# A change to a kernel

A Trainium2 kernel in raw Bass. Each change is traced through the code before it is run; then its result is given, and at the end why.

## The inputs

From the reference program:

~~~python
kernel_name = 'mk_decoder_postln_d2_seqx_r8_2ffb65'
~~~

The reference program's inputs, by name, type and shape:

~~~text
x: float32 [2, 256, 512]
ctx_4096: float32 [2, 512, 512]
mask_1x1xSxS2_ff0: float32 [1, 1, 256, 512]
L0_attn_wq: float32 [4096, 512]
L0_attn_wk: float32 [1024, 512]
L0_attn_wv: float32 [1024, 512]
L0_attn_wo: float32 [512, 4096]
L0_xattn_x1_scale: float32 [1]
L0_xattn_x1_zp: float32 [1]
L0_xattn_x2_scale: float32 [1]
L0_xattn_x2_zp: float32 [1]
L0_ffn_W_res: float32 [16, 512]
L0_ffn_W_pre: float32 [4, 512]
L0_ffn_W_post: float32 [4, 512]
L0_ffn_H_res_base: float32 [4, 4]
L0_ffn_H_pre_base: float32 [4]
L0_ffn_H_post_base: float32 [4]
L0_ffn_gate: float32 [1]
L0_ffn_W_branch: float32 [128, 128]
L1_attn_Wq: float32 [4096, 512]
L1_attn_Wk: float32 [1024, 512]
L1_attn_Wv: float32 [1024, 512]
L1_attn_Wo: float32 [512, 4096]
L1_attn_Wg: float32 [4096, 512]
L1_attn_Win: float32 [32, 512]
L1_attn_dt_bias: float32 [32]
L1_attn_A_log_bias: float32 [32]
L1_attn_gnorm_w: float32 [128]
L1_xattn_Wq: float32 [4096, 512]
L1_xattn_Wk: float32 [1024, 512]
L1_xattn_Wv: float32 [1024, 512]
L1_xattn_Wo: float32 [512, 4096]
L1_xattn_q_norm_w: float32 [128]
L1_xattn_k_norm_w: float32 [128]
L1_ffn_weight: float32 [512, 512]
L1_ffn_bias: float32 [512]
L1_ffn_lora_A: float32 [3, 16, 512]
L1_ffn_lora_B: float32 [3, 512, 16]
L1_ffn_lora_start_indices: int32 [4]
~~~

## The kernel

This version passes the check below. Parts that the changes do not touch are left out, as marked.

~~~python
from contextlib import ExitStack
import math
import concourse.bass as bass
from concourse import mybir
F32 = mybir.dt.float32
F32R = mybir.dt.float32r
BF16 = mybir.dt.bfloat16
I32 = mybir.dt.int32
ALU = mybir.AluOpType
ACT = mybir.ActivationFunctionType
AX = mybir.AxisListType
P = 128
B, L, D = 2, 256, 512
T = B * L
NT = T // P
KC = D // P
C = 512
CT = C // P
HD = 128
NG, GH = 8, 4
STEPS = GH * B
# ... lines 22 to 25 left out
SINK_BLOCK = 10
TAU = 0.1
STREAMS = 4
LORA, RANK = 3, 16
ROUND = 12582912.0
def decoder_kernel(nc, a, out):
    sems = {}
    with ExitStack() as ctx:
# ... lines 34 to 39 left out
        def sem(name):
            if name not in sems:
                sems[name] = ctx.enter_context(nc.semaphore(name))
            return sems[name]
        def due(value):
            return not isinstance(value, int) or value > 0
        x = sb("x", [P, NT, D])
        xT = sb("xT", [P, KC, T])
        wq = [sb(f"wq{i}", [P, KC, GH * HD]) for i in range(2)]
        wkv = [sb(f"wkv{i}", [P, KC, 2 * HD]) for i in range(2)]
        wo = [sb(f"wo{i}", [P, GH, D]) for i in range(2)]
        wg = [sb(f"wg{i}", [P, KC, GH * HD]) for i in range(2)]
        qT = [sb(f"qT{i}", [P, GH, T]) for i in range(2)]
        kT = [sb(f"kT{i}", [P, B * C]) for i in range(2)]
# ... lines 54 to 56 left out
        logit = [sb(f"logit{i}", [P, 2, C]) for i in range(2)]
        prob = [sb(f"prob{i}", [P, 2, C]) for i in range(2)]
        probT = [sb(f"probT{i}", [P, CT, L]) for i in range(2)]
        ident = sb("ident", [P, P])
# ... lines 61 to 65 left out
        rmax = [sb(f"rmax{i}", [P, 8]) for i in range(2)]
        rsum = [sb(f"rsum{i}", [P, 8]) for i in range(2)]
# ... lines 68 to 71 left out
        bank = [ctx.enter_context(nc.psum_tensor(f"bank{i}", [P, 512], F32)) for i in range(8)]
        q2 = sb("q2", [P, B * CT, D])
        quant = sb("quant", [P, 6])
        wmix = sb("wmix", [P, KC, 24])
        base = sb("base", [P, 24])
        gate = sb("gate", [P, 4])
# ... lines 78 to 101 left out
        low = sb("low", [64, T])
# ... lines 103 to 107 left out
        def groups(engine, body, count=NG):
# ... lines 109 to 121 left out
        def rope_psum_copies(eng, l, g, j, src):
            eng.wait_ge(sem(f"{l}_proj"), 5 * g + j + 1)
            if due(5 * g + j - 1):
                eng.wait_ge(sem(f"{l}_rope"), 5 * g + j - 1)
            eng.activation(tmp[j % 2][:, :], src[:, :], ACT.Copy)
            eng.activation(tmp[2 + j % 2][0:64, :], src[64:128, :], ACT.Copy)
            eng.activation(tmp[2 + j % 2][64:128, :], src[0:64, :], ACT.Copy).then_inc(sem(f"{l}_unproj"), 1)
        def rope_sin_part(eng, l, g, j):
            eng.wait_ge(sem(f"{l}_unproj"), 5 * g + j + 1)
            if due(5 * g + j - 1):
                eng.wait_ge(sem(f"{l}_rope"), 5 * g + j - 1)
            eng.tensor_tensor(halves(tmp[4 + j % 2]), halves(tmp[2 + j % 2]), per_batch(sin),
                              ALU.mult).then_inc(sem(f"{l}_sinp"), 1)
        def rope_sum(eng, l, g, j, dst):
            eng.wait_ge(sem(f"{l}_unproj"), 5 * g + j + 1)
            eng.tensor_tensor(halves(tmp[j % 2]), halves(tmp[j % 2]), per_batch(cos),
                              ALU.mult).then_inc(sem(f"{l}_cosp"), 1)
            eng.wait_ge(sem(f"{l}_cosp"), 5 * g + j + 1)
            eng.wait_ge(sem(f"{l}_sinp"), 5 * g + j + 1)
            eng.tensor_tensor(dst, tmp[j % 2][:, :], tmp[4 + j % 2][:, :],
                              ALU.add).then_inc(sem(f"{l}_rope"), 1)
        def halves(t):
            return t[:, :].rearrange("p (b l) -> p b l", b=B)
        def per_batch(t):
            return t[:, :].unsqueeze(1).broadcast_to([P, B, L])
# ... lines 147 to 151 left out
        def split(pool, high, low, t, ready):
            one = ones[:, 0:1].broadcast_to([P, t.shape[2]])
            for c in range(t.shape[1]):
                last = pool.tensor_tensor(high[:, c, :], t[:, c, :], one, ALU.mult)
            last.then_inc(sem("split"), 1)
            pool.wait_ge(sem("split"), ready - 1)
            for c in range(t.shape[1]):
                last = pool.tensor_tensor(low[:, c, :], t[:, c, :], high[:, c, :].bitcast(F32), ALU.subtract)
            last.then_inc(sem("split"), 1)
        def project_split(eng, dst, w, cols, rhs, done):
            for c in range(KC):
                last = product(eng, dst, (w[0][:, c, cols], w[1][:, c, cols]), (rhs[0][c][:, :], rhs[1][c][:, :]),
                               c == 0, c == KC - 1)
            last.then_inc(sem(done), 1)
        def out_split(eng, l, dst, t, heads, w):
            cols = slice(t * P, (t + 1) * P)
            for h in heads:
                last = product(eng, dst[:, :], (att_high[:, h, cols], att_low[:, h, cols]),
                               (w[0][:, h, :], w[1][:, h, :]), h == 0, h == GH - 1)
            if heads[-1] == GH - 1:
                last.then_inc(sem(f"{l}_out"), 1)
        def residual_add(eng, l, g, t, src):
            eng.wait_ge(sem(f"{l}_out"), 4 * g + t + 1)
            if due(4 * (g - 1) + t + 1):
                eng.wait_ge(sem(f"{l}_added"), 4 * (g - 1) + t + 1)
            eng.tensor_tensor(x[:, t, :], x[:, t, :], src[:, :], ALU.add).then_inc(sem(f"{l}_added"), 1)
        OUT_BANKS = [3, 4, 1, 0]
        def l0_load_group(sp, g, p):
            for name, dst, used, per in (("wkv", wkv, "kvdone", 1), ("wq", wq, "proj", 5), ("wo", wo, "out", 4)):
                if due(per * (g - 1)):
                    sp.wait_ge(sem(f"l0_{used}"), per * (g - 1))
                sp.dma_start(dst[p][:, :, :], a[f"l0_{name}"][bass.ds(g, 1)].rearrange("a p c n -> (a p) c n"))\
                  .then_inc(sem(f"l0_{name}{p}"), 16)
        att_high = over("att_high", [P, GH, T], "attT0")
        att_low = over("att_low", [P, GH, T], "attT1")
        wq_high = [over(f"wq_high{i}", [P, KC, GH * HD], f"wg{i}") for i in range(2)]
        wq_low = [over(f"wq_low{i}", [P, KC, GH * HD], f"wq{i}") for i in range(2)]
        wo_low = [over(f"wo_low{i}", [P, GH, D], f"wo{i}") for i in range(2)]
        l0_wo_high = over("l0_wo_high", [P, GH, D], "wg1")
        l0_wk = [over(f"l0_wk{i}", [P, KC, HD], f"kT{i}", T * 4) for i in range(2)]
        l0_xT = ([over(f"l0_xT_high{c}", [P, T], host, at) for c, (host, at) in
                  enumerate((("sig0", 0), ("sig1", 0), ("amask", 0), ("amask", C * 4)))],
# ... lines 194 to 236 stand in the diff
                    pe.matmul(dst[:, 0:P], q0, k0, start=True, stop=False)
                    pe.matmul(dst[:, 0:P], identb[:, :], causal[:, :], start=False, stop=True)
                    pe.matmul(dst[:, P:3 * P], q1, kT[p][:, b * L:(b + 1) * L], start=True, stop=False,
                              skip_group_check=True)
# ... lines 241 to 313 stand in the diff
            def value(n, p):
# ... lines 315 to 421 stand in the diff
                        dve.wait_ge(sem("l0_exp"), 8 * g + s - 1)
# ... lines 423 to 489 stand in the diff
                   .then_inc(sem("low_part"), 1)
            for c in range(KC):
                dve.wait_ge(sem("high_part"), KC + c + 1)
                dve.tensor_tensor(wq_low[0][:, c, :], wq[0][:, c, :], wq_high[0][:, c, :].bitcast(F32),
# ... lines 494 to 505 stand in the diff
            for t in range(NT + 1):
                if t < NT:
                    add(t)
                if t:
                    dve.wait_ge(sem(done), before + t)
                    dve.bn_stats(stat[:, t - 1, :], x[:, t - 1, :]).then_inc(sem("ln_stat"), 1)
        def ln_vector(dve, n):
            for t in range(NT):
                dve.wait_ge(sem("ln_stat"), 2 * NT * n + t + 1)
                dve.bn_aggr(mv[:, t, :], stat[:, t, :]).then_inc(sem("ln_stat"), 1)
            dve.wait_ge(sem("ln_stat"), 2 * NT * (n + 1))
            dve.tensor_scalar(lnr[:, 0, :], mv[:, :, 1], LN_EPS, None, ALU.add).then_inc(sem("ln_var"), 1)
            dve.wait_ge(sem("ln_rstd"), n + 1)
            for t in range(NT):
                dve.tensor_scalar(x[:, t, :], x[:, t, :], mv[:, t, 0:1], lnr[:, 1, t:t + 1],
                                  ALU.subtract, ALU.mult).then_inc(sem("ln_x"), 1)
# ... lines 522 to 525 left out
        def ln_tensor(pe, n):
            for t in range(NT):
                pe.wait_ge(sem("ln_x"), NT * n + t + 1)
                for c in range(KC):
                    last = pe.transpose(bank[TURN_BANKS[t]][:, c * P:(c + 1) * P], x[:, t, c * P:(c + 1) * P],
                                        ident[:, :])
                last.then_inc(sem("ln_turn"), 1)
        def ln_split(dve, n):
            for t in range(NT):
                dve.wait_ge(sem("ln_xT"), NT * n + t + 1)
                cols = slice(t * P, (t + 1) * P)
                dve.tensor_tensor(xT_low[:, :, cols],
                                  bank[TURN_BANKS[t]][:, :].rearrange("p (c t) -> p c t", c=KC),
                                  xT_high[:, :, cols].bitcast(F32), ALU.subtract).then_inc(sem("low_part"), 1)
        def ln_scalar(act, n, high=None):
            for t in range(NT):
                act.wait_ge(sem("ln_turn"), NT * n + t + 1)
                dst = xT[:, :, t * P:(t + 1) * P] if high is None else high[:, :, t * P:(t + 1) * P]
                act.activation(dst,
                               bank[TURN_BANKS[t]][:, :].rearrange("p (c t) -> p c t", c=KC), ACT.Copy)\
                   .then_inc(sem("ln_xT"), 1)
        def fake_quant(eng, t, k, done, seen=0):
            s, z, r = quant[:, 2 * k:2 * k + 1], quant[:, 2 * k + 1:2 * k + 2], quant[:, 4 + k:5 + k]
            src, dst = t if isinstance(t, tuple) else (t, t)
            for n, (a0, a1, o0, o1) in enumerate(((r, z, ALU.mult, ALU.add), (0.0, 255.0, ALU.max, ALU.min),
                                                  (ROUND, ROUND, ALU.add, ALU.subtract),
                                                  (z, s, ALU.subtract, ALU.mult))):
                if n:
                    if due(seen + n):
                        eng.wait_ge(sem(done), seen + n)
                eng.tensor_scalar(dst, src if n == 0 else dst, a0, a1, o0, o1).then_inc(sem(done), 1)
# ... lines 557 to 567 left out
        def cross_tensor(pe):
            q1 = attT[0]
            pe.wait_ge(sem("quant_c"), 4 * B * CT)
# ... lines 571 to 599 left out
        def step(dve, ins):
            tally[0] += 1
            ins.then_inc(sem("vector_step"), 1)
            dve.wait_ge(sem("vector_step"), tally[0])
# ... lines 604 to 609 left out
        def mix_vector(dve):
# ... lines 611 to 628 left out
            dve.tensor_tensor(e, pp, mb, ALU.subtract).then_inc(sem("soft_in"), 1)
            z4, t4, h4 = rows4(zlog[:, :, :]), rows4(ztmp[:, :, :]), rows4(hres[:, :, :])
            step(dve, dve.tensor_scalar(zlog[:, :, :], mix[:, :, 0:16], 1.0 / TAU, None, ALU.mult))
            for side in range(2):
                src = z4 if side == 0 else h4
# ... lines 634 to 637 left out
                dve.tensor_tensor(t4, src, wide(mx), ALU.subtract).then_inc(sem("sink_in"), 1)
                dve.wait_ge(sem("sink_exp"), side + 1)
                t_lines = t4 if side == 0 else rows4(ztmp[:, :, :], True)
                dve.tensor_reduce(vec4(zsm[:, 2, :]), t_lines, AX.X, ALU.add).then_inc(sem("sink_sum"), 1)
# ... lines 642 to 657 left out
            first = SINK_BLOCK - 1
# ... lines 659 to 679 left out
            done = [0] * NT
            def stats(t):
                dve.wait_ge(sem("mixed"), done[t])
                dve.bn_stats(stat[:, t, :], x[:, t, :]).then_inc(sem("ln_stat"), 1)
            for t in range(NT):
# ... lines 685 to 687 left out
                at = [0] * STREAMS
                for j in range(STREAMS):
# ... lines 690 to 696 left out
                    for i in range(STREAMS):
                        acci = acc[:, i * P:(i + 1) * P]
                        h = hres[:, t, i * 4 + j:i * 4 + j + 1]
                        if due(at[i]):
                            dve.wait_ge(sem("mixed"), at[i])
# ... lines 702 to 712 left out
        def sink_rounds(eng, who, r0, n, h4=None, over_rows=None, over_cols=None):
            for k in range(n):
                for side in range(2):
# ... lines 716 to 731 left out
                    eng.tensor_reduce(vec4(zsm[:, 2 + side, :]), lines, AX.X, ALU.add).then_inc(sem("norm4"), 1)
# ... lines 733 to 735 left out
                    eng.reciprocal(factor, zsm[:, 2 + side, :]).then_inc(sem("norm4"), 1)
                    eng.wait_ge(sem("norm4"), 3 * half_step + 2)
                    eng.tensor_tensor(h4, h4, wide(factor), ALU.mult).then_inc(sem("norm4"), 1)
        def sink_scalar(act):
# ... lines 740 to 742 left out
            act.activation(gate[:, 1:2], gate[:, 1:2], ACT.Exp).then_inc(sem("soft_exp"), 1)
# ... lines 744 to 787 left out
        def low_weights(eng, done, high, low, t):
            for c in range(KC):
                last = eng.tensor_tensor(low[:, c, :], t[:, c, :], high[:, c, :].bitcast(F32), ALU.subtract)
            last.then_inc(sem(done), 1)
# ... lines 792 to 810 left out
        def dt_turn(pe):
            pe.wait_ge(sem("dt_vector"), 4)
            for n in range(10):
                src, at = ((row(6), n * P), (row(5), (n - 4) * P), (row(7), (n - 8) * L))[(n >= 4) + (n >= 8)]
                last = pe.transpose(bank[5][:, n * 32:(n + 1) * 32], src[:, at:at + P], ident[0:32, 0:32])
            last.then_inc(sem("dt_turn"), 1)
        def dt_scalar(act):
# ... lines 818 to 820 left out
            for c in range(KC):
                act.activation(xT_high[:, c, :], xT[:, c, :], ACT.Copy).then_inc(sem("high_part"), 1)
# ... lines 823 to 827 left out
            for b in range(B):
                last = act.activation(row(7)[:, b * L:b * L + P], row(6)[:, b * L:b * L + P], ACT.Exp, scale=-1.0,
                                      bias=row(6)[:, b * L + P - 1:b * L + P])
# ... lines 831 to 834 left out
        def dt_vector(dve):
            dve.wait_ge(sem("dt_scalar"), 1)
            step(dve, dve.tensor_scalar(hvec[:, 3:4], hvec[:, 2:3], -1.0, None, ALU.mult))
            for c in range(KC):
                dve.wait_ge(sem("high_part"), L1_HIGH + 2 + c + 1)
                dve.tensor_tensor(l1_xT[1][c], xT[:, c, :], l1_xT[0][c].bitcast(F32), ALU.subtract)\
                   .then_inc(sem("low_part"), 1)
# ... lines 842 to 864 left out
        def l1_load_keys(sp, g, p):
            if due(g - 1):
                sp.wait_ge(sem("l1_kvdone"), g - 1)
            sp.dma_start(wkv[p][:, :, :], weights_of("l1_wkv", g)).then_inc(sem(f"l1_wkv{p}"), 16)
        def l1_load_queries(sp, g):
            if due(5 * g):
                sp.wait_ge(sem("l1_proj"), 5 * g)
            sp.dma_start(wq[0][:, :, :], weights_of("l1_wq", g)).then_inc(sem("l1_wq0"), 16)
# ... lines 873 to 876 left out
        def l1_load_outputs(sp, g):
            if due(4 * g):
                sp.wait_ge(sem("l1_out"), 4 * g)
            sp.dma_start(wo[0][:, :, :], weights_of("l1_wo", g)).then_inc(sem("l1_wo0"), 16)
# ... lines 881 to 886 left out
        def l1_load_rows(sp, g, p):
            for b in range(B):
                if due(2 * (g - 1)):
                    sp.wait_ge(sem("l1_dexp"), 2 * (g - 1))
                src = a["g_rows"][bass.ds(GH * g, GH), b * L:(b + 1) * L]
                sp.dma_start(grow(b, p), src.unsqueeze(0).broadcast_to([P, GH, L])).then_inc(sem(f"l1_rows{b}{p}"), 16)
        def l1_tensor(pe):
            def body(g, p):
# ... lines 895 to 911 left out
                def scores(b):
                    for n, (kt, qt) in enumerate(((0, 0), (0, 1), (1, 1))):
                        if due(6 * g + 3 * (b - 1) + n + 1):
                            pe.wait_ge(sem("l1_w"), 6 * g + 3 * (b - 1) + n + 1)
                        pe.matmul(bank[3 + n][:, :], kT[p][:, b * L + kt * P:b * L + (kt + 1) * P],
                                  qT[p][:, :, b * L + qt * P:b * L + (qt + 1) * P], start=True, stop=True)\
                          .then_inc(sem("l1_score"), 1)
# ... lines 919 to 935 left out
                    pe.wait_ge(sem("att_low"), L1_ATT + 4 * g + n)
# ... lines 937 to 941 left out
                    pe.wait_ge(sem("att_low"), L1_ATT + 4 * g + t + 1)
                    out_split(pe, "l1", bank[L1_OUT[t]], t, [0, 1, 2, 3], (l1_wo_high, wo_low[0]))
                pe.wait_ge(sem("split"), L0_SPLIT + 4 * g + 2)
# ... lines 945 to 948 left out
                pe.wait_ge(sem("att_low"), L1_ATT + 4 * g)
# ... lines 950 to 954 left out
                pe.wait_ge(sem("split"), L0_SPLIT + 4 * g + 3)
# ... lines 956 to 961 left out
                pe.wait_ge(sem("split"), L0_SPLIT + 4 * g + 4)
# ... lines 963 to 975 left out
                pe.wait_ge(sem("low_part"), L1_LOW + KC + g + 1)
# ... lines 977 to 985 left out
            pe.wait_ge(sem("low_part"), L1_LOW + KC)
            groups(nc.tensor, body)
        def l1_scalar(act):
            def body(g, p, last_group):
# ... lines 990 to 997 left out
                def sigmoid(t):
# ... lines 999 to 1002 left out
                    at = 3 * (4 * g + t)
# ... lines 1004 to 1016 left out
                def headed(n):
                    act.wait_ge(sem("l1_zturn"), 4 * g + n + 1)
                    if due(4 * g):
                        act.wait_ge(sem("l1_out"), 4 * g)
                    act.activation(att_high[:, :, n * P:(n + 1) * P],
                                   bank[2][:, :].rearrange("p (h t) -> p h t", h=GH), ACT.Copy,
                                   scale=dvec[:, 0:1]).then_inc(sem("l1_headed"), 1)
# ... lines 1024 to 1091 left out
        def l1_vector(dve):
            def body(g, p, last_group):
# ... lines 1094 to 1133 left out
                def rest(n):
                    dve.wait_ge(sem("l1_headed"), 4 * g + n + 1)
                    at = (slice(None), slice(None), slice(n * P, (n + 1) * P))
                    dve.scalar_tensor_tensor(att_low[at], bank[2][:, :].rearrange("p (h t) -> p h t", h=GH),
                                             dvec[:, 0:1], att_high[at].bitcast(F32), ALU.mult, ALU.subtract)\
                       .then_inc(sem("att_low"), 1)
# ... lines 1140 to 1179 left out
        KV_BANKS = [2, 7]
# ... lines 1181 to 1218 left out
        def kv_copy(act, unit):
# ... lines 1220 to 1224 left out
            src = bank[KV_BANKS[n % 2]][:, :].rearrange("p (t c) -> p t c", t=2)
# ... lines 1226 to 1259 left out
        def x_tensor(pe):
            def query(n, p, h):
                if h == 0:
                    pe.wait_ge(sem("split"), x_wq_ready(n))
# ... lines 1264 to 1287 left out
            def body(g, p, last_group):
# ... lines 1289 to 1292 left out
                def scores(s):
# ... lines 1294 to 1319 left out
                        pe.wait_ge(sem("att_low"), X_LOW + 8 * g + s - 1)
# ... lines 1321 to 1349 left out
                pe.wait_ge(sem("split"), x_wo_ready(g, last_group))
                pe.wait_ge(sem("x_scaled"), 16 * g + 16)
                pe.wait_ge(sem("att_low"), X_LOW + 8 * g + 6)
# ... lines 1353 to 1355 left out
                pe.wait_ge(sem("att_low"), X_LOW + 8 * g + 8)
# ... lines 1357 to 1401 left out
                def exps(s):
                    act.wait_ge(sem("x_max"), 8 * g + s + 1)
                    if due(16 * g + 2 * (s - 1)):
                        act.wait_ge(sem("x_turn"), 16 * g + 2 * (s - 1))
                    for c in range(2):
                        last = act.activation(prob[s % 2][:, c, :], logit[s % 2][:, c, :], ACT.Exp,
                                              bias=rmax[s % 2][:, c:c + 1], accum_out=rsum[s % 2][:, c:c + 1])
                    last.then_inc(sem("x_exp"), 1)
                def turned(s):
                    if due(8 * g + s - 1):
                        act.wait_ge(sem("x_value"), 8 * g + s - 1)
                    for half_ in range(2):
                        act.wait_ge(sem("x_turn"), 16 * g + 2 * s + half_ + 1)
                        act.activation(probT[s % 2][:, 2 * half_:2 * half_ + 2, :].rearrange("p a b -> p (a b)"),
                                       bank[5 + half_][:, :], ACT.Copy).then_inc(sem("x_turned"), 1)
                def headed(s):
                    h, b = s // B, s % B
                    if s == 0:
                        if due(4 * g):
                            act.wait_ge(sem("x_out"), 4 * g)
                    act.wait_ge(sem("x_value"), 8 * g + s + 1)
                    act.activation(att_high[:, h, b * L:(b + 1) * L], bank[VALUE_BANKS[s % 2]][:, 0:L],
                                   ACT.Copy).then_inc(sem("x_headed"), 1)
# ... lines 1425 to 1521 left out
                def normalise(s):
                    dve.wait_ge(sem("x_exp"), 8 * g + s + 1)
                    dve.reciprocal(rsum[s % 2][:, 2:4], rsum[s % 2][:, 0:2]).then_inc(sem("x_recip"), 1)
                    dve.wait_ge(sem("x_recip"), 8 * g + s + 1)
                    for c in range(2):
                        last = dve.tensor_scalar(prob[s % 2][:, c, :], prob[s % 2][:, c, :],
                                                 rsum[s % 2][:, 2 + c:3 + c], None, ALU.mult)
                    last.then_inc(sem("x_norm"), 1)
# ... lines 1530 to 1534 left out
                                      ALU.subtract).then_inc(sem("att_low"), 1)
# ... lines 1536 to 1583 left out
                pe.wait_ge(sem("low"), 2)
# ... lines 1585 to 1599 left out
                                  sel[:, b:b + 1], None, ALU.mult).then_inc(sem("low"), 1)
# ... lines 1601 to 1609 left out
            sp.dma_start(xT[:, :, :], a["xT"]).then_inc(sem("ld_xT"), 16)
# ... lines 1611 to 1617 left out
                sp.dma_start(dst, a[name].broadcast_to([P, dst.shape[1]])).then_inc(sem("ld_small"), 16)
            for dst, name in ((wmix[:, :, :], "wmix"), (branch[:, :], "branch"), (eye4[:, :], "eye4")):
                sp.dma_start(dst, a[name]).then_inc(sem("ld_small"), 16)
# ... lines 1621 to 1627 left out
            sp.wait_ge(sem("l0_score"), 8 * NG)
            sp.wait_ge(sem("l0_out"), 4 * NG)
# ... lines 1630 to 1720 left out
            pe.wait_ge(sem("low_part"), L1_LOW + KC + NG + NT)
# ... lines 1722 to 1742 left out
def kernel(**inputs):
# ... lines 1744 to 1761 left out
    key = np.where(rows < 35, 0.5, np.where(rows < 107, 1.5, 1.0)).astype(f32)
    first = np.where(rows[:P, None] >= 107, key[None, :P], f32(1.0))
# ... lines 1764 to 1811 left out
    aps["g_rows"] = nc.dram_tensor("g_rows", (NG * GH, T), mb.dt.float32, kind="Internal").ap()
# ... lines 1813 to 1818 left out
~~~

## The check

Each version is built for the chip and then run in the instruction-level simulator with its race detector on. The run must end, and the outputs must be finite and agree with the reference within bounds. A version can fail by a data race, a semaphore race, a deadlock, NaN or inf, wrong values, a read of memory that it has not written, or a refusal by the build. The simulator fills memory that was never written with NaN and refuses most reads of bytes that still belong to an earlier tile.

## Change 1, to the kernel above

~~~diff
--- before.py
+++ after.py
@@ -194,43 +194,51 @@
                  [over(f"l0_xT_low{c}", [P, T], host, C * 4)
                   for c, host in enumerate(("logit0", "logit1", "prob0", "prob1"))])
         def l0_wk_ready(n):
-            return 2 if isinstance(n, int) and n == 0 else 6 * n - 2
-        def l0_wo_ready(g, last):
-            return 46 if last else 6 * g + 8
-        L0_SPLIT = 46
+            return 2 * n + 2
+        def l0_wq_chunk(n, c):
+            return 2 * KC * (n - 1) + c + 1
+        def l0_wo_chunk(g, c, last):
+            return KC * (2 * g + (0 if last else 1)) + c + 1
+        L0_SPLIT = 2 * NG
+        L0_LATE = [3, 4]
+        def l0_step(p, s):
+            return (p, s // GH, s % GH) if s >= 0 else (1 - p, 1, STEPS + s - GH)
         def l0_tensor(pe):
-            def loads(n, p):
-                return 8 * (n - p) + 16
-            def key(n, p):
+            def key(n, freed):
                 pe.wait_ge(sem("split"), l0_wk_ready(n))
-                if due(5 * n):
-                    pe.wait_ge(sem("l0_unproj"), 5 * n)
-                project_split(pe, bank[0][:, :], l0_wk, slice(0, HD), l0_xT, "l0_proj")
-            def value(n, p):
-                pe.wait_ge(sem(f"l0_wkv{p}"), loads(n, p))
-                if due(8 * (n - 1)):
-                    pe.wait_ge(sem("l0_headed"), 8 * (n - 1))
-                for t in range(NT):
+                if freed:
+                    pe.wait_ge(sem(freed[0]), freed[1])
+                project_split(pe, bank[1][:, :], l0_wk, slice(0, HD), l0_xT, "l0_proj")
+            def value(n, p, tiles):
+                if tiles[0] == 0:
+                    pe.wait_ge(sem(f"l0_wkv{p}"), 8 * (n - p) + 16)
+                    if due(5 * n - 1):
+                        pe.wait_ge(sem("l0_unproj"), 5 * n - 1)
+                for t in tiles:
                     for c in range(KC):
-                        last = pe.matmul(bank[2][:, t * P:(t + 1) * P], xT[:, c, t * P:(t + 1) * P],
+                        last = pe.matmul(bank[6][:, t * P:(t + 1) * P], xT[:, c, t * P:(t + 1) * P],
                                          wkv[p][:, c, HD:2 * HD], start=(c == 0), stop=(c == KC - 1))
-                last.then_inc(sem("l0_kvdone"), 1)
-            def query(n, p, h):
-                if isinstance(n, int) and n == 0:
-                    pe.wait_ge(sem("low_part"), 2 * KC)
-                else:
-                    pe.wait_ge(sem("split"), 6 * n)
-                if due(5 * n + h):
-                    pe.wait_ge(sem("l0_unproj"), 5 * n + h)
-                project_split(pe, bank[(h + 1) % 2][:, :], (wq_high[0], wq_low[p]),
-                              slice(h * HD, (h + 1) * HD), l0_xT, "l0_proj")
+                if tiles[-1] == NT - 1:
+                    last.then_inc(sem("l0_kvdone"), 1)
+            def query(n, p, h, dst, freed):
+                if h == 0:
+                    if isinstance(n, int) and n == 0:
+                        pe.wait_ge(sem("low_part"), 2 * KC)
+                    else:
+                        pe.wait_ge(sem("l0_split"), l0_wq_chunk(n, KC - 1))
+                if freed:
+                    pe.wait_ge(sem(freed[0]), freed[1])
+                project_split(pe, dst[:, :], (wq_high[0], wq_low[p]), slice(h * HD, (h + 1) * HD), l0_xT, "l0_proj")
             def body(g, p, last):
+                n = g + 1
+                first = isinstance(g, int) and g == 0
                 def scores(s):
-                    h, b = s // B, s % B
+                    b, h = s // GH, s % GH
                     dst = bank[3 + s % 2]
                     if due(8 * g + s - 1):
                         pe.wait_ge(sem("l0_scaled"), 8 * g + s - 1)
-                    pe.wait_ge(sem("l0_rope"), 5 * g + 2 + h)
+                    if b == 0:
+                        pe.wait_ge(sem("l0_rope"), 5 * g + 2 + h)
                     k0 = kT[p][:, b * L:b * L + P]
                     q0 = qT[p][:, h, b * L:b * L + P]
                     q1 = qT[p][:, h, b * L + P:(b + 1) * L]
@@ -241,73 +249,82 @@
                     pe.matmul(dst[:, 2 * P:3 * P], identb[:, :], causal[:, :], start=False, stop=True,
                               skip_group_check=True).then_inc(sem("l0_score"), 1)
                 def turn_probs(s):
-                    dst = bank[5 + s % 2]
                     pe.wait_ge(sem("l0_norm"), 8 * g + s + 1)
-                    if due(8 * g + s - 1):
-                        pe.wait_ge(sem("l0_turned"), 8 * g + s - 1)
+                    if due(8 * g + s):
+                        pe.wait_ge(sem("l0_turned"), 8 * g + s)
                     src = prob[s % 2][:, 0, :]
                     for at in (0, P, 2 * P):
-                        done = pe.transpose(dst[:, at:at + P], src[:, at:at + P], ident[:, :])
+                        done = pe.transpose(bank[5][:, at:at + P], src[:, at:at + P], ident[:, :])
                     done.then_inc(sem("l0_turn"), 1)
                 def values(s):
-                    h, b = s // B, s % B
+                    at, b, h = l0_step(p, s)
                     dst = bank[7 if s % 2 == 0 else 2]
                     pe.wait_ge(sem("l0_turned"), 8 * g + s + 1)
-                    pe.wait_ge(sem("l0_v"), g + 1 if last else g + 2)
+                    if s == 0:
+                        pe.wait_ge(sem("l0_v"), g + 1)
                     if due(8 * g + s - 1):
                         pe.wait_ge(sem("att_low"), 8 * g + s - 1)
                     pt = probT[s % 2][:, :, :].rearrange("p a b -> p (a b)")
-                    pe.matmul(dst[:, 0:L], v[p][:, 2 * b, :], pt[:, 0:L], start=True, stop=False,
+                    pe.matmul(dst[:, 0:L], v[at][:, 2 * b, :], pt[:, 0:L], start=True, stop=False,
                               skip_group_check=True)
-                    pe.matmul(dst[:, P:L], v[p][:, 2 * b + 1, :], pt[:, L:L + P], start=False, stop=True,
+                    pe.matmul(dst[:, P:L], v[at][:, 2 * b + 1, :], pt[:, L:L + P], start=False, stop=True,
                               skip_group_check=True).then_inc(sem("l0_value"), 1)
-                def pair(step, h):
-                    step(B * h)
-                    step(B * h + 1)
-                n = None if last else g + 1
-                if due(4 * g):
-                    pe.wait_ge(sem("l0_added"), 4 * g)
-                pair(scores, 0)
-                if not last:
-                    key(n, 1 - p)
-                pair(turn_probs, 0)
-                pair(scores, 1)
-                if not last:
-                    value(n, 1 - p)
-                pair(values, 0)
-                pair(turn_probs, 1)
-                pair(scores, 2)
-                if not last:
-                    query(n, 1 - p, 0)
-                pair(values, 1)
-                if not last:
-                    query(n, 1 - p, 1)
-                pair(turn_probs, 2)
-                pair(scores, 3)
-                if not last:
-                    query(n, 1 - p, 2)
-                pair(values, 2)
-                if not last:
-                    query(n, 1 - p, 3)
-                pair(turn_probs, 3)
-                w = (l0_wo_high, wo_low[p])
-                pe.wait_ge(sem("split"), l0_wo_ready(g, last))
-                pe.wait_ge(sem("l0_scaled"), 8 * g + 8)
-                pe.wait_ge(sem("att_low"), 8 * g + 6)
-                out_split(pe, "l0", bank[3], 0, [0, 1, 2], w)
-                pair(values, 3)
-                out_split(pe, "l0", bank[4], 1, [0, 1, 2], w)
-                pe.wait_ge(sem("att_low"), 8 * g + 8)
-                out_split(pe, "l0", bank[3], 0, [3], w)
-                out_split(pe, "l0", bank[4], 1, [3], w)
-                pe.wait_ge(sem("l0_unproj"), 5 * (g + 2) if not last else 5 * NG)
-                out_split(pe, "l0", bank[1], 2, [0, 1, 2, 3], w)
-                out_split(pe, "l0", bank[0], 3, [0, 1, 2, 3], w)
+                def out_early(t):
+                    pe.wait_ge(sem("l0_split"), l0_wo_chunk(g, KC - 1, last))
+                    pe.wait_ge(sem("att_low"), 8 * g + 4)
+                    if last:
+                        pe.wait_ge(sem("l0_added"), 4 * g - t)
+                    else:
+                        pe.wait_ge(sem("l0_unproj"), 5 * n + t + 2)
+                    out_split(pe, "l0", bank[t], t, [0, 1, 2, 3], (l0_wo_high, wo_low[p]))
+                def out_late(t):
+                    pe.wait_ge(sem("att_low"), 8 * g)
+                    if t == 2:
+                        pe.wait_ge(sem("l0_added"), 4 * g - 2)
+                    else:
+                        pe.wait_ge(sem("l0_unproj"), 5 * g + 5)
+                    out_split(pe, "l0", bank[3 - t], t, [0, 1, 2, 3], (l0_wo_high, wo_low[1 - p]))
+                for s in range(STEPS):
+                    scores(s)
+                    if s or not first:
+                        turn_probs(s - 1)
+                    if s == 0:
+                        query(g, p, 3, bank[0], ("l0_unproj", 2) if first else ("l0_added", 4 * g - 3))
+                    if s in (1, 2) and not first:
+                        out_late(s + 1)
+                    if not last:
+                        if s == 3:
+                            key(n, ("l0_unproj", 3) if first else ("l0_added", 4 * g - 1))
+                        if s == 4:
+                            query(n, 1 - p, 0, bank[0], ("l0_unproj", 5) if first else ("l0_added", 4 * g))
+                        if s == 5:
+                            query(n, 1 - p, 1, bank[1], ("l0_unproj", 5 * n + 1))
+                        if 2 <= s <= 5:
+                            value(n, 1 - p, (s - 2,))
+                    if s >= 6:
+                        out_early(s - 6)
+                    if s or not first:
+                        values(s - 1)
+                    if s == 7 and not last:
+                        query(n, 1 - p, 2, bank[6], ("l0_v", n + 1))
+                if last:
+                    w = (l0_wo_high, wo_low[p])
+                    turn_probs(7)
+                    pe.wait_ge(sem("l0_scaled"), 8 * g + 8)
+                    pe.wait_ge(sem("att_low"), 8 * g + 7)
+                    out_split(pe, "l0", bank[L0_LATE[0]], 2, [0, 1, 2], w)
+                    values(7)
+                    out_split(pe, "l0", bank[L0_LATE[1]], 3, [0, 1, 2], w)
+                    pe.wait_ge(sem("att_low"), 8 * g + 8)
+                    out_split(pe, "l0", bank[L0_LATE[0]], 2, [3], w)
+                    out_split(pe, "l0", bank[L0_LATE[1]], 3, [3], w)
+            pe.wait_ge(sem("ld_xT"), 2 * 16)
+            value(0, 0, (0, 1, 2, 3))
             pe.wait_ge(sem("low_part"), KC)
-            key(0, 0)
-            value(0, 0)
-            for h in range(GH):
-                query(0, 0, h)
+            key(0, None)
+            query(0, 0, 0, bank[0], None)
+            query(0, 0, 1, bank[1], ("l0_unproj", 1))
+            query(0, 0, 2, bank[6], ("l0_v", 1))
             pe.wait_ge(sem("ld_const"), 6 * 16)
             piped_groups(nc.tensor, body)
         def l0_scalar(act):
@@ -315,107 +332,118 @@
                 act.wait_ge(sem("l0_kvdone"), n + 1)
                 if due(8 * (n - 1)):
                     act.wait_ge(sem("l0_value"), 8 * (n - 1))
-                act.activation(v[p][:, 0:NT, :].rearrange("p a b -> p (a b)"), bank[2][:, :], ACT.Copy)\
+                act.activation(v[p][:, 0:NT, :].rearrange("p a b -> p (a b)"), bank[6][:, :], ACT.Copy)\
                    .then_inc(sem("l0_v"), 1)
             def body(g, p, last):
+                n = g + 1
+                first = isinstance(g, int) and g == 0
                 def exps(s):
                     act.wait_ge(sem("l0_max"), 8 * g + s + 1)
                     if due(8 * g + s - 1):
                         act.wait_ge(sem("l0_turn"), 8 * g + s - 1)
-                    for n, (at, to) in enumerate(((0, P), (P, 3 * P))):
+                    for m, (at, to) in enumerate(((0, P), (P, 3 * P))):
                         done = act.activation(prob[s % 2][:, 0, at:to], logit[s % 2][:, 0, at:to], ACT.Exp,
-                                              bias=rmax[s % 2][:, n:n + 1],
-                                              accum_out=rsum[s % 2][:, n:n + 1])
+                                              bias=rmax[s % 2][:, m:m + 1],
+                                              accum_out=rsum[s % 2][:, m:m + 1])
                     done.then_inc(sem("l0_exp"), 1)
                 def turned(s):
                     act.wait_ge(sem("l0_turn"), 8 * g + s + 1)
                     if due(8 * g + s - 1):
                         act.wait_ge(sem("l0_value"), 8 * g + s - 1)
                     act.activation(probT[s % 2][:, :, :].rearrange("p a b -> p (a b)")[:, 0:3 * P],
-                                   bank[5 + s % 2][:, 0:3 * P], ACT.Copy).then_inc(sem("l0_turned"), 1)
+                                   bank[5][:, 0:3 * P], ACT.Copy).then_inc(sem("l0_turned"), 1)
                 def headed(s):
-                    h, b = s // B, s % B
+                    at, b, h = l0_step(p, s)
+                    if s >= 0 and h == 0:
+                        if due(4 * g - 2 + 2 * b):
+                            act.wait_ge(sem("l0_out"), 4 * g - 2 + 2 * b)
                     act.wait_ge(sem("l0_value"), 8 * g + s + 1)
                     act.activation(att_high[:, h, b * L:(b + 1) * L], bank[7 if s % 2 == 0 else 2][:, 0:L],
                                    ACT.Copy).then_inc(sem("l0_headed"), 1)
-                def pair(step, h):
-                    step(B * h)
-                    step(B * h + 1)
-                n = None if last else g + 1
-                pair(exps, 0)
-                if not last:
-                    rope_psum_copies(act, "l0", n, 0, bank[0])
-                pair(turned, 0)
-                pair(exps, 1)
-                if not last:
-                    value(n, 1 - p)
-                if due(4 * g):
-                    act.wait_ge(sem("l0_out"), 4 * g)
-                pair(headed, 0)
-                pair(turned, 1)
-                pair(exps, 2)
-                if not last:
-                    rope_psum_copies(act, "l0", n, 1, bank[1])
-                pair(headed, 1)
-                if not last:
-                    rope_psum_copies(act, "l0", n, 2, bank[0])
-                pair(turned, 2)
-                pair(exps, 3)
-                if not last:
-                    rope_psum_copies(act, "l0", n, 3, bank[1])
-                pair(headed, 2)
-                if not last:
-                    rope_psum_copies(act, "l0", n, 4, bank[0])
-                pair(turned, 3)
-                pair(headed, 3)
+                def query_weights(chunks):
+                    act.wait_ge(sem(f"l0_wq{1 - p}"), 8 * (n - (1 - p)) + 16)
+                    act.wait_ge(sem("l0_proj"), 5 * g + 5)
+                    for c in chunks:
+                        act.activation(wq_high[0][:, c, :], wq[1 - p][:, c, :], ACT.Copy).then_inc(sem("l0_high"), 1)
+                def out_weights(chunks):
+                    act.wait_ge(sem(f"l0_wo{p}"), 8 * (g - p) + 16)
+                    if due(4 * g):
+                        act.wait_ge(sem("l0_out"), 4 * g)
+                    for c in chunks:
+                        act.activation(l0_wo_high[:, c, :], wo[p][:, c, :], ACT.Copy).then_inc(sem("l0_high"), 1)
+                for s in range(STEPS):
+                    if s or not first:
+                        turned(s - 1)
+                    exps(s)
+                    if s in (1, 2) and not last:
+                        query_weights((2 * s - 2, 2 * s - 1))
+                    if s in (3, 4):
+                        out_weights((2 * s - 6, 2 * s - 5))
+                    if s == 0:
+                        rope_psum_copies(act, "l0", g, 4, bank[0])
+                    if 3 <= s <= 5 and not last:
+                        rope_psum_copies(act, "l0", n, s - 3, bank[(1, 0, 1)[s - 3]])
+                    if s == 6 and not last:
+                        value(n, 1 - p)
+                    if s or not first:
+                        headed(s - 1)
+                    if s == 7 and not last:
+                        rope_psum_copies(act, "l0", n, 3, bank[6])
+                if last:
+                    turned(7)
+                    headed(7)
             act.wait_ge(sem("ld_xT"), 2 * 16)
             for c in range(KC):
                 act.activation(l0_xT[0][c][:, :], xT[:, c, :], ACT.Copy).then_inc(sem("high_part"), 1)
+            value(0, 0)
             act.wait_ge(sem("l0_wq0"), 16)
             for c in range(KC):
                 act.activation(wq_high[0][:, c, :], wq[0][:, c, :], ACT.Copy).then_inc(sem("high_part"), 1)
-            rope_psum_copies(act, "l0", 0, 0, bank[0])
-            value(0, 0)
-            for h in range(GH):
-                rope_psum_copies(act, "l0", 0, h + 1, bank[(h + 1) % 2])
+            for j, k in enumerate((1, 0, 1, 6)):
+                rope_psum_copies(act, "l0", 0, j, bank[k])
             piped_groups(nc.scalar, body)
         def l0_gpsimd(pool):
-            def split_keys(n, p, ready):
+            def split_keys(n, p):
                 if due(8 * (n - p) + 16):
                     pool.wait_ge(sem(f"l0_wkv{p}"), 8 * (n - p) + 16)
                 if due(5 * (n - 1) + 1):
                     pool.wait_ge(sem("l0_proj"), 5 * (n - 1) + 1)
-                split(pool, l0_wk[0], l0_wk[1], wkv[p][:, :, 0:HD], ready)
+                split(pool, l0_wk[0], l0_wk[1], wkv[p][:, :, 0:HD], l0_wk_ready(n))
             def body(g, p, last):
                 n = g + 1
+                def low_chunks(chunks, at, high, low, t):
+                    for c in chunks:
+                        pool.wait_ge(sem("l0_high"), at(c))
+                        pool.tensor_tensor(low[:, c, :], t[:, c, :], high[:, c, :].bitcast(F32), ALU.subtract)\
+                            .then_inc(sem("l0_split"), 1)
+                def out_weights(chunks):
+                    low_chunks(chunks, lambda c: l0_wo_chunk(g, c, last), l0_wo_high, wo_low[p], wo[p])
+                rope_sin_part(pool, "l0", g, 4)
                 if not last:
-                    if due(8 * (n - (1 - p)) + 16):
-                        pool.wait_ge(sem(f"l0_wq{1 - p}"), 8 * (n - (1 - p)) + 16)
-                    if due(5 * n):
-                        pool.wait_ge(sem("l0_proj"), 5 * n)
-                    split(pool, wq_high[0], wq_low[1 - p], wq[1 - p], 6 * n)
+                    low_chunks((0, 1, 2, 3), lambda c: l0_wq_chunk(n, c), wq_high[0], wq_low[1 - p], wq[1 - p])
+                out_weights((0, 1))
+                if not last:
                     rope_sin_part(pool, "l0", n, 0)
-                pool.wait_ge(sem(f"l0_wo{p}"), 8 * (g - p) + 16)
-                if due(4 * g):
-                    pool.wait_ge(sem("l0_out"), 4 * g)
-                split(pool, l0_wo_high, wo_low[p], wo[p], l0_wo_ready(g, last))
+                out_weights((2, 3))
                 if not last:
                     rope_sin_part(pool, "l0", n, 1)
+                    rope_sin_part(pool, "l0", n, 2)
                 if not isinstance(g, int) or g < NG - 2:
-                    split_keys(g + 2, p, l0_wk_ready(g + 2))
+                    split_keys(g + 2, p)
                 if not last:
-                    for j in range(2, 5):
-                        rope_sin_part(pool, "l0", n, j)
+                    rope_sin_part(pool, "l0", n, 3)
             pool.wait_ge(sem("ld_xT"), 2 * 16)
-            split_keys(0, 0, l0_wk_ready(0))
+            split_keys(0, 0)
             pool.wait_ge(sem("ld_const"), 6 * 16)
             rope_sin_part(pool, "l0", 0, 0)
-            split_keys(1, 1, l0_wk_ready(1))
-            for j in range(1, 5):
+            split_keys(1, 1)
+            for j in range(1, 4):
                 rope_sin_part(pool, "l0", 0, j)
             piped_groups(nc.gpsimd, body)
         def l0_vector(dve):
             def body(g, p, last):
+                n = g + 1
+                first = isinstance(g, int) and g == 0
                 def maxima(s):
                     dve.wait_ge(sem("l0_score"), 8 * g + s + 1)
                     if due(8 * g + s - 1):
@@ -423,67 +451,64 @@
                     dve.tensor_tensor(logit[s % 2][:, 0, 0:3 * P], bank[3 + s % 2][:, 0:3 * P], keys[:, :],
                                       ALU.mult).then_inc(sem("l0_scaled"), 1)
                     dve.wait_ge(sem("l0_scaled"), 8 * g + s + 1)
-                    for n, (at, to) in enumerate(((0, P), (P, 3 * P))):
-                        done = dve.tensor_reduce(rmax[s % 2][:, n:n + 1], logit[s % 2][:, 0, at:to], AX.X,
+                    for m, (at, to) in enumerate(((0, P), (P, 3 * P))):
+                        done = dve.tensor_reduce(rmax[s % 2][:, m:m + 1], logit[s % 2][:, 0, at:to], AX.X,
                                                  ALU.max, negate=True)
                     done.then_inc(sem("l0_max"), 1)
                 def normalise(s):
                     dve.wait_ge(sem("l0_exp"), 8 * g + s + 1)
                     dve.reciprocal(rsum[s % 2][:, 2:4], rsum[s % 2][:, 0:2]).then_inc(sem("l0_recip"), 1)
                     dve.wait_ge(sem("l0_recip"), 8 * g + s + 1)
-                    for n, (at, to) in enumerate(((0, P), (P, 3 * P))):
+                    for m, (at, to) in enumerate(((0, P), (P, 3 * P))):
                         done = dve.tensor_scalar(prob[s % 2][:, 0, at:to], prob[s % 2][:, 0, at:to],
-                                                 rsum[s % 2][:, 2 + n:3 + n], None, ALU.mult)
+                                                 rsum[s % 2][:, 2 + m:3 + m], None, ALU.mult)
                     done.then_inc(sem("l0_norm"), 1)
                 def rest(s):
-                    h, b = s // B, s % B
+                    at, b, h = l0_step(p, s)
                     dve.wait_ge(sem("l0_headed"), 8 * g + s + 1)
                     at = (slice(None), h, slice(b * L, (b + 1) * L))
                     dve.tensor_tensor(att_low[at], bank[7 if s % 2 == 0 else 2][:, 0:L],
                                       att_high[at].bitcast(F32), ALU.subtract).then_inc(sem("att_low"), 1)
-                def pair(step, h):
-                    step(B * h)
-                    step(B * h + 1)
                 def quantise(k):
                     if isinstance(g, int) and g in (1, NG - 2):
                         t = k + (0 if g == 1 else CT)
-                        dve.wait_ge(sem("ld_ctx"), 16)
+                        if t == 0:
+                            dve.wait_ge(sem("ld_small"), 6 * 16)
+                            dve.reciprocal(quant[:, 4:6], quant[:, 0:4:2])
+                            dve.tensor_scalar(gate[:, 1:2], gate[:, 0:1], -1.0, 80.0, ALU.mult, ALU.min)\
+                               .then_inc(sem("quant"), 1)
+                            dve.wait_ge(sem("quant"), 1)
+                            dve.wait_ge(sem("ld_ctx"), 16)
                         fake_quant(dve, q2[:, t, :], 1, "quant_c", 4 * t)
-                n = None if last else g + 1
-                pair(maxima, 0)
-                pair(normalise, 0)
-                pair(maxima, 1)
-                quantise(0)
-                if not last:
-                    if due(8 * (n - 1)):
-                        dve.wait_ge(sem("l0_score"), 8 * (n - 1))
-                    rope_sum(dve, "l0", n, 0, kT[1 - p][:, 0:T])
-                pair(normalise, 1)
-                pair(rest, 0)
-                pair(maxima, 2)
-                pair(rest, 1)
-                pair(normalise, 2)
-                quantise(1)
-                if not last:
-                    rope_sum(dve, "l0", n, 1, qT[1 - p][:, 0, :])
-                pair(maxima, 3)
-                if not last:
-                    rope_sum(dve, "l0", n, 2, qT[1 - p][:, 1, :])
-                pair(rest, 2)
-                pair(normalise, 3)
-                if not last:
-                    rope_sum(dve, "l0", n, 3, qT[1 - p][:, 2, :])
-                quantise(2)
-                pair(rest, 3)
-                if not last:
-                    rope_sum(dve, "l0", n, 4, qT[1 - p][:, 3, :])
-                quantise(3)
+                for s in range(STEPS):
+                    maxima(s)
+                    if s >= 2 or not first:
+                        rest(s - 2)
+                    if s == 0 and not first:
+                        residual_add(dve, "l0", g - 1, 1, bank[1])
+                    if s in (2, 3) and not first:
+                        residual_add(dve, "l0", g - 1, s, bank[3 - s])
+                    if s == 7 and not last:
+                        if first:
+                            dve.wait_ge(sem("ld_x"), 16)
+                        residual_add(dve, "l0", g, 0, bank[0])
+                    normalise(s)
+                    if s < 2:
+                        rope_sum(dve, "l0", g, s + 3, qT[p][:, s + 2, :])
+                    if 4 <= s <= 6 and not last:
+                        if s == 4:
+                            if due(8 * g):
+                                dve.wait_ge(sem("l0_score"), 8 * g)
+                            rope_sum(dve, "l0", n, 0, kT[1 - p][:, 0:T])
+                        else:
+                            rope_sum(dve, "l0", n, s - 4, qT[1 - p][:, s - 5, :])
+                    if s in (2, 3, 6, 7):
+                        quantise((2, 3, 6, 7).index(s))
                 if last:
-                    sums_and_stats(dve, 0, lambda t: residual_add(dve, "l0", g, t, bank[OUT_BANKS[t]]),
-                                   "l0_added", 4 * g)
-                else:
-                    for t in range(NT):
-                        residual_add(dve, "l0", g, t, bank[OUT_BANKS[t]])
+                    rest(6)
+                    rest(7)
+                    homes = [bank[0], bank[1], bank[L0_LATE[0]], bank[L0_LATE[1]]]
+                    sums_and_stats(dve, 0, lambda t: residual_add(dve, "l0", g, t, homes[t]), "l0_added", 4 * g)
             for c in range(KC):
                 dve.wait_ge(sem("high_part"), c + 1)
                 dve.tensor_tensor(l0_xT[1][c][:, :], xT[:, c, :], l0_xT[0][c][:, :].bitcast(F32), ALU.subtract)\
@@ -494,12 +519,8 @@
                                   ALU.subtract).then_inc(sem("low_part"), 1)
             dve.wait_ge(sem("ld_const"), 6 * 16)
             rope_sum(dve, "l0", 0, 0, kT[0][:, 0:T])
-            for h in range(GH):
+            for h in range(2):
                 rope_sum(dve, "l0", 0, h + 1, qT[0][:, h, :])
-            dve.wait_ge(sem("ld_x"), 16)
-            dve.wait_ge(sem("ld_small"), 6 * 16)
-            dve.reciprocal(quant[:, 4:6], quant[:, 0:4:2])
-            dve.tensor_scalar(gate[:, 1:2], gate[:, 0:1], -1.0, 80.0, ALU.mult, ALU.min).then_inc(sem("quant"), 1)
             piped_groups(nc.vector, body)
         TURN_BANKS = [5, 6, 7, 2]
         def sums_and_stats(dve, n, add, done, before):
~~~

### Trace

1. The hunks, in order.
 - Helpers: `l0_wk_ready` becomes 2n+2, `L0_SPLIT` becomes 2*NG, and `l0_wq_chunk`, `l0_wo_chunk` and `l0_step` are new.
 - PE prologue and body: keys move to bank 1, values to bank 6, queries to banks 0, 1, 6 and 0. Turned probabilities use bank 5 only. Steps become batch-major, and the output products of tiles 2 and 3 slip into the next group.
 - ACT: it now makes the high parts of wq and wo (`l0_high`), with new rope and copy places.
 - Pool: `split` serves only the keys, and `low_chunks` counts `l0_split`.
 - DVE: `rest` lags two steps, residuals are spread out, and the quant reciprocal and the `ld_x` wait move.
 - Prologues: `value(0, 0, (0, 1, 2, 3))` now precedes `key(0, None)`, and the DVE ropes only j=0..2.

2. Do the `split` totals still fit? There are 8 key splits (n=0, n=1, then g+2 for g=0..5) of two increments each, so 16 = 2*NG. Call n waits for 2n+1 between its halves and ends at 2n+2. The old 46 was 16+14+16, which now loses wq and wo. `L0_SPLIT` agrees.

3. Do the chunk counts fit? ACT increments `l0_high` four times for wq of n and four times for wo of g. At g=0 the counts are 1..4 and 5..8. At g=3, `l0_wq_chunk(4, c)` gives 25..28 and wo gives 29..32. At g=7 only wo remains: `KC * (2 * g + 0) + c + 1` is 57..60, after 56. Pool follows the same order. Closed.

4. Negative steps: `l0_step(p, -1)` gives (1-p, 1, 3) and s=-2 gives (1-p, 1, 2). With 8g+s+1, `values(-1)` waits for `l0_turned` 8g, the last step of g-1. Python's -1 % 2 is 1, matching s=7. `l0_v` is waited on only at s=0, and `values(-1)` reads the older v. ACT overwrites v[1-p] at s=6 after `l0_value` 8g, which `values(-1)` supplies. Closed.

5. Bank 0 over a middle group g=3.
 - `query(3, p, 3, ...)` waits for `l0_added` 9, so residual tile 0 of group 2 has been read.
 - `out_late(3)` waits for `l0_unproj` 20, so j=4 has been copied.
 - `query(4, ., 0)` waits for `l0_added` 12, so tile 3 has been added.
 - `out_early(0)` waits for `l0_unproj` 22, so query 0 has been copied.
 Each reuse has its wait.

6. Banks 1 and 6. Bank 1 runs `out_late(2)` (`l0_added` 10, past tile 1), `key(4)` (`l0_added` 11), `query 1` (`l0_unproj` 21) and `out_early(1)` (`l0_unproj` 23). In bank 6, the value tiles wait for `l0_unproj` 5n-1, the copy of j=3, and query 2 waits for `l0_v` n+1. In the last group, `out_early` waits for `l0_added` 28 and 27 instead, and banks 3 and 4 wait for `l0_scaled` 64. Closed.

7. Can the body deadlock? At s=1 PE waits in `out_late(2)` for `att_low` 8g. That needs DVE `rest(-1)` at s=1, which follows `maxima(1)`; its scores were issued earlier in PE's s=1. `rest(-1)` needs ACT `headed(-1)` at s=0, after PE's `values(-1)` at s=0. At s=4 PE's query 0 needs wq chunks, which ACT makes at s=1 and 2 after `l0_proj` 5g+5 (PE s=0). Pool's wo chunks 2 and 3 come after the sin part of j=0, whose copy ACT makes at s=3. No cycle appears.

8. Does tmp[0] survive from j=4 to the next j=0? On `l0_rope` the copy of (n,0) waits only for 5n-1, which covers j=3. ACT reaches it after `exps(3)`, which waits for `l0_max` 8g+4. DVE counts that after `rope_sum(g, 4)` at its s=1, and the Trainium skill's VectorE section calls the queue strict FIFO. `maxima(3)` also comes two steps after that sum. Closed.

9. att_high and att_low reuse: `headed(0)` waits for `l0_out` 4g-2, so tiles 0 and 1 of g-1 have been read. `headed(4)` waits for 4g, so the late tiles have been read. `l0_wo_high` is rewritten after `l0_out` 4g. DMA into wo[p] for g waits for 4(g-1), past the late outputs of g-2. For g=2 into wq[0], the wait is `l0_proj` 5, which all five products of group 0 supply. Closed.

10. wkv remains: who still reads wkv[p] when it is reloaded? `l0_load_group` does `sp.wait_ge(sem(f"l0_{used}"), per * (g - 1))` with `("wkv", wkv, "kvdone", 1)`. At g=2 it waits for `l0_kvdone` 1 and then writes all of `dst[p][:, :, :]`, that is wkv[0], key columns included.

11. The other reader is Pool: `split(pool, l0_wk[0], l0_wk[1], wkv[p][:, :, 0:HD], l0_wk_ready(n))`. Both its loops read `t[:, c, :]`, so wkv[0] stays in use until `split` reaches 2. Before the change PE ran `key(0, 0)` and then `value(0, 0)`. `key` waited for `split` 2, so `l0_kvdone` 1 also proved that Pool had finished.

12. Now PE runs `pe.wait_ge(sem("ld_xT"), 2 * 16)`, `value(0, 0, (0, 1, 2, 3))`, and only then `key(0, None)`. `value` with n=0 waits for `l0_wkv0` 16, and `due(-1)` is false. Its last matmul raises `l0_kvdone` to 1 with no wait on `split` before it. Pool starts its eight operations from the same two loads, so the two run side by side.

13. Does another wait order the DMA after Pool? The visible waits in SP's group load are `kvdone`, `proj` and `out`. At g=1 all three are for 0 and vanish. At g=2 wkv is the first name, so neither `l0_proj` 5 nor `l0_out` 4 stands before it. Lines 1602 to 1627 of SP's queue are partly left out, and whether one holds a further wait cannot be seen. On the printed lines nothing orders the group 2 write after Pool's group 0 reads.

14. Do other groups share this? For n=1, `key(1)` at s=3 waits for `split` 4, and the last value tile at s=5 raises `l0_kvdone` to 2. Pool is therefore finished before group 3 reloads wkv[1]. Only group 0 has the reversed order.

15. The rest briefly: the `quant` reciprocal runs once, at g=1 with t=0, before its first reader, and `ld_x` is waited for before the first residual. New ACT operands are SBUF or PSUM reads, and Pool touches SBUF only. No fault is seen there.

16. Forecast: the bank rotation and the counters hold. The weak place is the prologue, where value before key lets `l0_kvdone` 1 release the reload of wkv[0] while Pool may still read its key columns. A race detector should report that pair, a DMA write against Pool reads. The doubt is an unseen SP wait.

Verdict before the run: it fails with a data race (chance of passing: 27 in 100).

### Result

The version failed with a data race.

~~~text
RaceCondition: Single-core race (core 0)
WRITE(wkv0) without proper synchronization with prior op READ(wkv0) which is Pool instruction #11, but this WRITE is only synchronized with Pool instructions through #4. The current op is SDMA packets on HWDGE queue of SP (qSPDynamicHW) engines 0,1,2,3,4,5,6,7,8,9,10,11,12,13,14,15 (#22 on engine 0).
Prior Instruction I-3156 :  PL TensorTensor wait:S[split]>=1 out=[dt.float32r@l0_wk1_59_set:[[512, 128], [1, 128]]] in=[dt.float32@wkv0_set:[[1024, 128], [1, 128]], dt.float32@l0_wk0_58_set:[[512, 128], [1, 128]]] op=AluOpType.subtract 
Current Instruction I-120 :  SP DMACopy out=[dt.float32@wkv0_set:[[1024, 128], [1, 1024]], R64[SP_bcreg0_lo:SP_bcreg0_hi]] in=[dt.float32@in_l0_wkv_set:R[SP_tmp_118][[1024, 128], [1, 1024]], R64[SP_bcreg0_lo:SP_bcreg0_hi]] queue=qSPDynamicHW mode=Copy oob_is_err=True cce_op=AluOpType.bypass single_packet=False ant_dge_precooked=True  update:S[l0_wkv0]+=16
~~~

## Trying a fix

Steps 10 to 13 found this fault: Pool #11, I-3156, is a subtraction from `split` for n=0, and SP's I-120 reloads `wkv0`. The repair must order each reload after Pool's key split; waiting in `l0_load_group` keeps value before key.

~~~diff
--- before.py
+++ after.py
@@ -181,4 +181,6 @@
                 if due(per * (g - 1)):
                     sp.wait_ge(sem(f"l0_{used}"), per * (g - 1))
+                    if name == "wkv":
+                        sp.wait_ge(sem("split"), 2 * (g - 1))
                 sp.dma_start(dst[p][:, :, :], a[f"l0_{name}"][bass.ds(g, 1)].rearrange("a p c n -> (a p) c n"))\
                   .then_inc(sem(f"l0_{name}{p}"), 16)
~~~

Group g reloads the buffer of group g-2, whose key split ends at `split` 2(g-1), so both Pool loops precede the DMA. For g=2 the count is 2, which needs nothing from SP's later loads; from g=3 `l0_kvdone` already implies it. Later `split` increments follow a key product that waited for the counted ones. The main risk is a second fault hidden in the new rotation of banks and waits. Chance of passing: 80 in 100.

The patched version passed the check.

The run confirms the cause and shows no second fault under this check; the patched version was not run on a chip. The patch cures the fault and keeps value before key. Only the g=2 wait supplies missing order; from g=3 the added waits repeat what `l0_kvdone` proves. That the g=2 count needs nothing from SP's later loads rests partly on left-out lines, since Pool's key split also waits for `ld_xT` 32 and the full order of SP's queue is not printed; the run ended without a deadlock. It gives up the possibility that SP issues the group 2 reload before Pool's group 0 key split ends.

## Why change 1 failed

The deciding rule is in the Trainium skill's overview: engines run in parallel, and only semaphores order them. A count on PE's semaphore proves that Pool has finished only if PE waited for Pool, directly or through another engine, before raising it.

Before the change, `key(0, 0)` supplied that wait ahead of `value(0, 0)`. A chip has the same hole, since the DMA could replace key weights that Pool still reads; whether timing would hit it is not run.

The trace in hindsight. Steps 10 to 12 decided it.

Step 4 says "`l0_v` is waited on only at s=0". That holds inside `values`; `query(n, 1 - p, 2, bank[6], ("l0_v", n + 1))` waits on it too at s=7, as step 6 itself uses.

Step 8 credits "the Trainium skill's VectorE section" with strict FIFO. The PSUM and TensorE pages state that.

Step 13 rested on left-out SP lines; "only synchronized with Pool instructions through #4" settles that no unseen wait covered the read.

To carry over. When instructions on one engine are reordered, check every wait on their completion semaphores: a count that used to follow another engine's read of a shared buffer may no longer prove that the read finished before the buffer is overwritten.
